# A change to a kernel

A Trainium2 kernel in raw Bass. Each change is traced through the code before it is run; then its result is given, and at the end why.

## The inputs

From the reference program:

~~~python
kernel_name = 'mk_vit_tower_cls_d2_tok_img1024_r4_e57fae'
~~~

The reference program's inputs, by name, type and shape:

~~~text
x: float32 [32, 256, 256, 1]
cls_tok: float32 [1, 1, 256]
L0_tok_Wa: float32 [1024, 1]
L0_tok_ba: float32 [1]
L0_tok_Wd1: float32 [3072, 3]
L0_tok_bd1: float32 [3]
L0_tok_Wd2: float32 [12288, 3]
L0_tok_bd2: float32 [3]
L0_tok_Wd3: float32 [49152, 3]
L0_tok_bd3: float32 [3]
L0_attn_wq: float32 [1024, 256]
L0_attn_wk: float32 [256, 256]
L0_attn_wv: float32 [256, 256]
L0_attn_wo: float32 [256, 1024]
L0_attn_q_norm_w: float32 [1024]
L0_attn_k_norm_w: float32 [256]
L0_ffn_weight: float8_e4m3fn [256, 256]
L0_ffn_weight_scale: float32 []
L0_ffn_bias: float32 [256]
L1_attn_w_qkv: float32 [768, 256]
L1_attn_w_proj: float32 [256, 256]
L1_attn_b_proj: float32 [256]
L1_attn_q_gamma: float32 [16]
L1_attn_q_beta: float32 [16]
L1_attn_k_gamma: float32 [16]
L1_attn_k_beta: float32 [16]
L1_ffn_w_gate: float32 [8, 256]
L1_ffn_w1: float32 [8, 256, 128]
L1_ffn_w2: float32 [8, 128, 256]
L1_ffn_w3: float32 [8, 256, 128]
L1_ffn_sw1: float32 [256, 256]
L1_ffn_sw2: float32 [256, 256]
L1_ffn_sw3: float32 [256, 256]
L1_ffn_expert_bias: float32 [8]
~~~

## The kernel

This version passes the check below. Parts that the changes do not touch are left out, as marked.

~~~python
from contextlib import ExitStack
from itertools import chain
import numpy as np
import concourse.bass as bass
from concourse import mybir
ALU = mybir.AluOpType
ACT = mybir.ActivationFunctionType
F32 = mybir.dt.float32
BF16 = mybir.dt.bfloat16
U8 = mybir.dt.uint8
I32 = mybir.dt.int32
AX_X = mybir.AxisListType.X
ABSMAX = bass.bass_isa.ReduceOp.absmax
P = 128
NB = 32
T = 257
TP = T + 1
C = 2
TT = 86
TILES = [(0, 86), (86, 86), (172, 85)]
H = 16
KV = 4
WINDOW = 128
NE = 8
HID = 128
NCOL = NB * 3
# ... lines 27 to 32 left out
MASKED = -1e30
SLOPES = [float(np.float32(np.float32(2.0 ** (-8.0 / H)) ** np.float32(n + 1))) for n in range(H)]
class Signal:
    def __init__(self, sem, per):
        self.sem, self.per = sem, per
    def at(self, i, k):
        return i * self.per + k
class Chain:
    def __init__(self, eng, signal, i):
        self.eng, self.sem, self.per, self.i, self.n = eng, signal.sem, signal.per, i, 0
    def mark(self, ins):
        self.n += 1
        ins.then_inc(self.sem, 1)
    def sync(self):
        self.eng.wait_ge(self.sem, self.i * self.per + self.n)
    def step(self, ins):
        self.mark(ins)
        self.sync()
    def end(self):
        assert self.n == self.per, (self.n, self.per)
SPAN_A, SPAN_B, SPAN_C = 1.0, 1.0, 0.8
STRETCHES = {"token": 20, "first": 34, "att0": 44, "middle": 45, "att1": 40, "last": 14}
def stretches(name, part):
    n = 0
    for _ in part:
        n += 1
        yield
    assert n == STRETCHES[name], (name, n)
# ... lines 61 to 76 left out
    def part(name, i):
        return name, parts[name](i)
    def a_round(i):
        weave(part("att0", i), (SPAN_B, [part("middle", i - 1)]),
              (SPAN_C, [part("last", i - 2), part("token", i + 1)]))
        weave(part("att1", i - 1), (SPAN_A, [part("first", i + 1)]))
# ... lines 83 to 97 left out
    def __init__(self, n, src, work, banks, signal):
        self.src, (self.cen, self.csq, self.small, self.xn) = src, work
        self.mean_bank, self.var_bank = banks
        self.src_ready = signal(f"h{n}_ready", 1)
        self.mean_done = signal(f"mean{n}_done", 1)
        self.centred = signal(f"centred{n}", 1)
        self.squared = signal(f"squared{n}", 1)
        self.root_done = signal(f"root{n}_done", 1)
        self.root_wide = signal(f"root{n}_wide", 1)
        self.done = signal(f"norm{n}_done", 1)
def build_tower(nc, a, out):
    with ExitStack() as ctx:
        def sb(name, shape, dt=F32):
            return ctx.enter_context(nc.sbuf_tensor("t_" + name, shape, dt))
        def sem(name):
            return ctx.enter_context(nc.semaphore(name))
        def signal(name, per):
            return Signal(sem(name), per)
        PS = ctx.enter_context(nc.psum_tensor("PS", [P, 8, 512], F32))
        loads = []
        def table(name, shape, dt=F32):
            t = sb(name, shape, dt)
            loads.append((t, a[name]))
            return t
# ... lines 122 to 180 left out
        h1 = sb("h1", [P, C, T])
        h2 = sb("h2", [P, C, T])
        h3 = sb("h3", [P, C, T])
        def work(name):
            return (sb("cen" + name, [P, C, T]), sb("csq" + name, [P, C, TP]), sb("small" + name, [TT, 4, 3]),
                    sb("xn" + name, [P, C, T]))
        works = [work(name) for name in "ab"]
        norms = [Norm(0, h0, works[0], (7, 4), signal), Norm(1, h1, works[1], (4, 5), signal),
                 Norm(2, h2, works[1], (4, 5), signal), Norm(3, h3, works[0], (6, 7), signal)]
        n0, n1, n2, n3 = norms
        qk = sb("qk", [P, 16, TP])
        sq = sb("sq", [P, 12, TP])
# ... lines 193 to 206 left out
        fq = qkb[:, 2:4, :]
        u1 = sb("u1", [P, 4, T])
        amax = u1[:, 0:2, :]
        sq1 = sb("sq1", [P, 4, TP])
        rsin = sq[:, 8:12, 0:T]
        root32 = sb("root32", [32, T])
        root1 = sb("root1", [TT, 4, 3, 32])
        qr = sb("qr", [P, 4, T])
        km = sb("km", [P, 4, 256])
        q1b = qkb[:, 0:2, :]
# ... lines 217 to 230 left out
        gate_in = rec[:, 0:C * T].rearrange("p (c t) -> p c t", c=C)
        hh = n3.cen
        osb = sb("osb", [TT, 3, 256])
        lg = sb("lg", [TT, NCOL, NE])
# ... lines 235 to 311 left out
        z_ready = signal("z_ready", 4)
        sums1 = signal("sums1", 1)
        rz_ready = signal("rz_ready", 1)
        rz_wide = signal("rz_wide", 4)
        y1_ready = signal("y1_ready", 4)
        proj1_done = signal("proj1_done", 1)
        gates = signal("gates", 1)
        gates_kept = signal("gates_kept", 2)
        gate_done = signal("gate_done", 2)
        gate_copied = signal("gate_copied", 2)
        value_done = signal("value_done", 2)
        hh_ready = signal("hh_ready", 2)
        out_tok = signal("out_tok", 3)
        out_copied = signal("out_copied", 3)
        out_stored = sem("out_stored")
        def inside(host, at, shape):
            names = " ".join("abcd"[:len(shape)])
            sizes = {"abcd"[n]: shape[n] for n in range(len(shape))}
            return host[0:TT, at:at + int(np.prod(shape))].rearrange(f"p ({names}) -> p {names}", **sizes)
        qkf = qk[:, :, :].rearrange("p n t -> p (n t)")
        sqf = sq[:, :, :].rearrange("p n t -> p (n t)")
        y0f = y0[:, :, :].rearrange("p n t -> p (n t)")
        N8 = NCOL * NE
        prob = inside(att, 0, [NCOL, NE])
        rt = inside(att, N8, [NCOL, NE])
        rk = inside(att, 2 * N8, [NCOL, NE])
        onehot = inside(att, 3 * N8, [NCOL, 2, NE])
        group = inside(sqf, 0, [NCOL, 2, NE])
        ge = inside(qkf, 0, [NCOL * 2, NE])
        g4 = inside(qkf, 2 * N8, [3, NCOL, 4])
        oh = inside(sqf, 2 * N8, [8, 64])
        ohw = inside(sqf, 2 * N8 + 512, [8, 64])
        he = inside(y0f, 0, [8, HID])
        hs = inside(y0f, 1024, [8, HID])
        u1f = u1[:, :, :].rearrange("p n t -> p (n t)")
        oht = u1f[0:64, 0:8 * TT]
        r1 = u1f[0:TT, 8 * TT:8 * TT + NCOL]
        weight = inside(u1f, 8 * TT + NCOL, [NCOL, 2])
        cnt = sb("cnt", [P, NE])
        offs = sb("offs", [TT, NE])
        u8sb = [t[0:NE, :, :].rearrange("p c n -> p (c n)").rearrange("p (g n) -> p g n", g=NE)
                for t in (wqk1, sw13)]
        ew1 = wq0
        ew3 = wo0[:, :, :].rearrange("p (c a) n -> p c (a n)", c=C)
        ew2 = biasf[:, :].bitcast(F32)[:, 0:NE * 256]\
            .rearrange("p (g n) -> p g n", g=NE)
        images_done = sem("images_done")
        experts_loaded = sem("experts_loaded")
        u64 = h1[0:64, 0, 0:2 * HID]
        acct = h2[0:64, 0, 0:HID]
        accT = h0[:, 0, 0:64]
        r8 = osb[0:8, 0, :]
        table_hidden = signal("table_hidden", 1)
        hidden_copied = sem("hidden_copied")
        u64_loaded = sem("u64_loaded")
        pairs_stored = sem("pairs_stored")
        pair_dram = nc.dram_tensor("pair_hidden", (NE, NE, 2, HID), F32, kind="Internal").ap()
        counts_ready = sem("counts_ready")
        counts_summed = sem("counts_summed")
        onehots_ready = signal("onehots_ready", 1)
        onehots_turned = signal("onehots_turned", 1)
        turned_copied = signal("turned_copied", 1)
        routed_up = signal("routed_up", 1)
        routed_tanh = signal("routed_tanh", 1)
        routed_h = signal("routed_h", 1)
        routed_added = signal("routed_added", 1)
        acc_copied = sem("acc_copied")
        acc_turned = sem("acc_turned")
        accT_ready = sem("accT_ready")
        routed_out = sem("routed_out")
        rows_loaded = sem("rows_loaded")
        rows_ready = sem("rows_ready")
        rows_stored = sem("rows_stored")
        tail_chain = sem("tail_chain")
        SETUP_DVE = 48
        SETUP_ACT = 4
        ROUNDS = NCOL // 4
        def wait_next(eng, count, signal):
            eng.reg_add(count, count, 1)
            eng.wait_ge(tables_loaded, 16 * len(loads))
            eng.wait_ge(signal.sem, count)
        block = ctx.enter_context(nc.Block())
        @block.sync
        def _(sp):
            for t, src in loads:
                sp.dma_start(t if isinstance(t, bass.AP) else t[:], src).then_inc(tables_loaded, 16)
            with sp.Fori(0, NB) as i:
                sp.wait_ge(image_read.sem, image_read.at(i, 1))
                sp.dma_start(img[:, :], a["x"][bass.ds(i, 1), :, :].rearrange("a p n -> (a p) n"))\
                    .then_inc(image_loaded, 16)
            sp.wait_ge(images_done, 1)
            sp.dma_start(ew1[:, :, :], a["ew1"]).then_inc(experts_loaded, 16)
            sp.dma_start(ew3, a["ew3"].rearrange("p c n -> p c n")).then_inc(experts_loaded, 16)
            sp.dma_start(ew2, a["ew2"]).then_inc(experts_loaded, 16)
            sp.wait_ge(hidden_copied, 2)
            for s in range(2):
                sp.dma_start(pair_dram[:, :, s, :], u8sb[s]).then_inc(pairs_stored, 16)
            sp.wait_ge(pairs_stored, 32)
            sp.dma_start(u64[:, :], pair_dram.rearrange("e g s n -> (e g) (s n)")).then_inc(u64_loaded, 16)
            sp.wait_ge(out_stored, 32 * NB + 32)
            sp.dma_start(r8, out[NB - 1, 0:8, :]).then_inc(rows_loaded, 16)
            sp.wait_ge(rows_ready, 1)
            sp.dma_start(out[NB - 1, 0:8, :], r8).then_inc(rows_stored, 16)
            sp.wait_ge(rows_stored, 16)
        @block.gpsimd
        def _(pool):
            G = nc.gpsimd
            n_ln = pool.alloc_register("n_ln")
            pool.reg_mov(n_ln, 0)
            def nothing(name, count=None):
                def part(i):
                    for _ in range(count or STRETCHES[name]):
                        yield
                return part
            def analyse(i):
                ch = Chain(pool, chain_pool, i)
                pool.wait_ge(image_loaded, i * 16 + 16)
                pool.wait_ge(rec_ready.sem, rec_ready.at(i, 1))
                x0 = img[:, :]
                rows = 8
                for lev in range(3):
                    n = [128, 32, 8][lev]
                    half = rows // 2
                    v = x0.rearrange("p (n e) -> p n e", e=2)
                    lo, hi = lohi[:, 0, 0:2 * n], lohi[:, 1, 0:2 * n]
                    ch.mark(G.tensor_tensor(lo, v[:, :, 0], v[:, :, 1], op=ALU.add))
                    sub = G.tensor_tensor(hi, v[:, :, 0], v[:, :, 1], op=ALU.subtract)
                    if lev == 0:
                        sub.then_inc(image_read.sem, 1)
                        ch.sync()
                        pool.wait_ge(image_read.sem, image_read.at(i, 2))
                    else:
                        ch.step(sub)
                    c0 = [0, 384, 480][lev]
# ... lines 446 to 448 left out
                    def sub_of(t, at):
                        return t[:, at:at + n].rearrange("p (r n) -> p r n", r=half)
# ... lines 451 to 454 left out
                    if lev < 2:
                        ch.step(av)
                    else:
                        av.then_inc(bands_ready.sem, 1)
                    x0 = avg[:, a0:a0 + n]
# ... lines 460 to 462 left out
            pool.reg_mov(n_factors, 0)
            n_steps = pool.alloc_register("n_steps")
            pool.reg_mov(n_steps, 0)
            marked = [0]
            def mark(ins):
                ins.then_inc(pool_steps, 1)
                marked[0] += 1
            def sync():
                pool.reg_add(n_steps, n_steps, marked[0])
                marked[0] = 0
                pool.wait_ge(tables_loaded, 16 * len(loads))
                pool.wait_ge(pool_steps, n_steps)
            def step(ins):
                mark(ins)
                sync()
            def first(i):
                yield from nothing("", 2)(i)
                yield from nothing("", 5)(i)
                if isinstance(i, int) and i < 2:
                    analyse(i + 1)
                for n in range(10):
                    if n not in (0, 8):
                        into = sq[:, 0 if n < 8 else 8, :]
                        pool.wait_ge(qk0_squared.sem, qk0_squared.at(i, n + 1))
                        add = G.tensor_tensor(into, into, sq[:, n, :], op=ALU.add)
                        if n < 9:
                            step(add)
                        else:
                            add.then_inc(squares_added.sem, 1)
                    yield
                yield from nothing("", 17)(i)
            def token(i):
# ... lines 495 to 499 left out
                for k, (c0, n, rows, at) in enumerate([(480, 8, 1, 0), (384, 32, 2, 8), (0, 128, 4, 40)]):
                    cur = rec[:, at:at + n].rearrange("p (r n) -> p r n", r=rows)
                    def band(s):
                        return coef[:, c0 + s * n:c0 + (s + 1) * n]
                    def weighed(s):
                        return syn[2][:, s * n:(s + 1) * n] if s < 2 else syn[3][:, 0:n]
                    lo = syn[0][:, 0:2 * n].rearrange("p (r e n) -> p r e n", r=rows, e=2)
                    hi = syn[1][:, 0:2 * n].rearrange("p (r e n) -> p r e n", r=rows, e=2)
# ... lines 508 to 522 left out
                    if k < 2:
                        step(odd)
                    else:
                        odd.then_inc(rec_ready.sem, 1)
                    yield
                yield
                yield
            def att1(i):
                yield from nothing("", 10)(i)
                if not (isinstance(i, int) and i + 3 >= NB):
                    analyse(i + 3)
                yield from nothing("", STRETCHES["att1"] - 10)(i)
            def middle(i):
                yield from nothing("", 5)(i)
                wait_next(pool, n_ln, n1.done)
                pool.partition_all_reduce(amax, n1.xn[:, :, :], P, ABSMAX).then_inc(absmax_done.sem, 1)
                yield from nothing("", STRETCHES["middle"] - 5)(i)
            schedule(pool, {"token": token, "first": first, "att0": nothing("att0"), "middle": middle,
                            "att1": att1, "last": nothing("last")})
        @block.tensor
        def _(pe):
            def mm(o, l, r, start=True, stop=True, loose=False):
                return pe.matmul(o, l, r, start=start, stop=stop, skip_group_check=loose)
            pe.wait_ge(tables_loaded, 16 * len(loads))
# ... lines 547 to 572 left out
            def token(i):
                for _ in range(10):
                    yield
                pe.wait_ge(dots_ready.sem, dots_ready.at(i, 1))
                mm(PS[:, 6, 0:10], ones[:, :], dots[:, :]).then_inc(logits_summed.sem, 1)
                yield
                pe.wait_ge(logits_shifted.sem, logits_shifted.at(i, 1))
                for _ in range(9):
                    yield
            def first(i):
                wait_next(pe, n_rec, rec_ready)
                for r in range(8):
# ... lines 585 to 640 left out
            def att0(i):
                def score(h):
                    j, g = h // 2, h // 4
                    if h >= 2:
                        pe.wait_ge(biased0.sem, biased0.at(i, h - 1))
                    for t in range(3):
                        (q0, qn), c0 = QR0[t], QC0[t]
                        o = PS[0:TT, h % 2, c0:c0 + qn]
                        mm(o, qk[:, 8 + 4 * (h % 2) + g, t * TT:(t + 1) * TT], qk[:, j, q0:q0 + qn], True, False)
                        m = mm(o, identb[:, h:h + 1].broadcast_to([P, TT]), shift0[:, q0:q0 + qn], False, True)
                    m.then_inc(scores0.sem, 1)
# ... lines 652 to 701 left out
                yield
                pe.wait_ge(n1.src_ready.sem, n1.src_ready.at(i, 1))
                yield
            def middle(i):
# ... lines 706 to 758 left out
                for n in range(4):
# ... lines 760 to 762 left out
                    else:
                        pe.wait_ge(qk1_normed.sem, qk1_normed.at(i, n + 3))
                    mm(PS[:, 4 + n % 2, 0:T], rotate[:, :], u1[:, n, :]).then_inc(qk1_turned.sem, 1)
                    yield
                yield
                pe.wait_ge(sin_done.sem, sin_done.at(i, 4))
                pe.wait_ge(last_ready.sem, last_ready.at(i, 1))
                for c in range(C):
                    m = mm(PS[0:H, 4, 0:T], qlast[:, c, :], qr[:, 2 + c, :], c == 0, c == C - 1)
                m.then_inc(rough_last.sem, 1)
                for t in range(2):
                    for c in range(C):
                        m = mm(PS[:, 5, H * t:H * t + H], qr[:, c, t * P:(t + 1) * P], klast[:, c, :],
                               c == 0, c == C - 1)
                m.then_inc(rough_last.sem, 1)
                yield
                pe.wait_ge(q1b_ready.sem, q1b_ready.at(i, 1))
                for h in range(H):
                    if h >= 2:
                        pe.wait_ge(rowmax1.sem, rowmax1.at(i, h - 1))
                    else:
                        pe.wait_ge(last_max.sem, last_max.at(i, h + 1))
                    pe.wait_ge(kmb_ready.sem, kmb_ready.at(i, h + 1))
# ... lines 786 to 797 left out
                for c in range(C):
                    mm(PS[0:H, 5, 0:T], klast[:, c, :], qr[:, c, :], c == 0, False)
                mm(PS[0:H, 5, 0:T], identb[:, :], shift1[:, :], False, True)
                pe.wait_ge(slast_ready.sem, slast_ready.at(i, 1))
                for t in range(2):
                    for c in range(C):
                        mm(PS[:, 4, H * t:H * t + H], qr[:, 2 + c, t * P:(t + 1) * P], qlast[:, c, :],
                           c == 0, False)
                    m = mm(PS[:, 4, H * t:H * t + H], onesb[:, :], slast[:, :], False, True)
                m.then_inc(last_scores.sem, 1)
                yield
                pe.wait_ge(last_probs.sem, last_probs.at(i, 2))
                yield
            def att1(i):
                def context(g):
# ... lines 813 to 816 left out
                    for t in range(2):
                        for h in heads:
                            k = 32 * (h % 4)
                            mm(PS[k:k + 32, 2 + g % 2, 0:256], v1x[:, t, h, :], pr1[:, h % 8, t, :], t == 0,
                               False, loose=True)
                        for h in heads:
                            k = 32 * (h % 4)
                            mm(PS[k:k + 32, 2 + g % 2, 256:257], v1x[:, t, h, :], pqlast[:, t, h:h + 1], False,
                               False, loose=True)
                    mm(PS[:, 2 + g % 2, 0:T], vlast[:, 4 * g:4 * g + 4, :], pklast[:, :], False, True,
                       loose=True).then_inc(pv1.sem, 1)
                for h in range(H):
                    c = h // 8
# ... lines 830 to 832 left out
                    for t in range(2):
                        o = PS[:, h % 2, 256 * t:256 * t + 256]
                        mm(o, km[:, h % 4, t * P:(t + 1) * P], qr[:, c, 0:256], True, False)
                        m = mm(o, identb[:, h:h + 1].broadcast_to([P, P]), shift1[:, 0:256], False, True)
                    m.then_inc(scores1.sem, 1)
                    yield
# ... lines 839 to 849 left out
                for n in range(4):
# ... lines 851 to 853 left out
                    if n >= 1:
                        yield
                        pe.wait_ge(y1_ready.sem, y1_ready.at(i, n))
                        for c in range(C):
                            mm(PS[:, 2 + c, 0:T], wp1[:, n - 1, c * P:(c + 1) * P], zz[:, n - 1, :], n == 1,
                               False, loose=True)
                yield
                pe.wait_ge(y1_ready.sem, y1_ready.at(i, 4))
                for c in range(C):
                    m = mm(PS[:, 2 + c, 0:T], wp1[:, 3, c * P:(c + 1) * P], zz[:, 3, :], False, True, loose=True)
                m.then_inc(proj1_done.sem, 1)
                yield
                pe.wait_ge(n3.src_ready.sem, n3.src_ready.at(i, 1))
                yield
            def last(i):
# ... lines 869 to 875 left out
                for n in range(2):
# ... lines 877 to 882 left out
                    if n:
                        pe.wait_ge(hh_ready.sem, hh_ready.at(i, 1))
                    else:
                        pe.wait_ge(gates_kept.sem, gates_kept.at(i, 2))
                    for c in range(C):
                        m = mm(PS[:, 7, 0:T], sw13[:, c, (2 + n) * P:(3 + n) * P], n3.xn[:, c, :],
                               c == 0, c == C - 1)
                    m.then_inc(value_done.sem, 1)
                    yield
                pe.wait_ge(gate_copied.sem, gate_copied.at(i, 2))
                pe.wait_ge(hh_ready.sem, hh_ready.at(i, 2))
                for t, (t0, tn) in enumerate(TILES):
                    bank = 6 + t % 2
                    if t == 2:
                        pe.wait_ge(out_copied.sem, out_copied.at(i, 1))
                    for c in range(C):
                        mm(PS[0:tn, bank, 0:256], hh[:, c, t0:t0 + tn], sw2[:, c, :], c == 0, False, loose=True)
                    for c in range(C):
                        m = mm(PS[0:tn, bank, c * P:(c + 1) * P], h3[:, c, t0:t0 + tn], ident[:, :],
                               False, c == C - 1, loose=True)
                    m.then_inc(out_tok.sem, 1)
                    yield
                pe.wait_ge(out_copied.sem, out_copied.at(i, 3))
                yield
            schedule(pe, {"token": token, "first": first, "att0": att0, "middle": middle, "att1": att1, "last": last})
            pe.wait_ge(gates_kept.sem, gates_kept.at(NB - 1, 2))
            pe.transpose(PS[0:64, 0, 0:P], ident[:, 0:64], ident[:, :]).then_inc(images_done, 1)
            pe.wait_ge(experts_loaded, 48)
            for s, w in enumerate((ew1, ew3)):
                for b in range(2):
                    for c in range(C):
                        m = mm(PS[0:8, 2 * s + b, 0:512], n3.xn[:, c, 0:8], w[:, c, 512 * b:512 * (b + 1)],
                               c == 0, c == C - 1)
            m.then_inc(table_hidden.sem, 1)
            pe.wait_ge(counts_ready, 1)
            mm(PS[:, 4, 0:NE], ones[0:TT, :], cnt[0:TT, :]).then_inc(counts_summed, 1)
            pe.wait_ge(u64_loaded, 16)
            pe.wait_ge(hidden_copied, 2)
            n_onehots = pe.alloc_register("n_onehots")
            pe.reg_mov(n_onehots, 0)
            with pe.Fori(0, ROUNDS) as r:
                wait_next(pe, n_onehots, onehots_ready)
                for n in range(8):
                    m = pe.transpose(PS[0:64, 4 + n // 4, (n % 4) * TT:(n % 4 + 1) * TT], ohw[:, n, :],
                                     ident[0:TT, 0:TT])
                m.then_inc(onehots_turned.sem, 1)
                pe.wait_ge(turned_copied.sem, turned_copied.at(r, 1))
                for n in range(8):
                    m = mm(PS[0:TT, n // 2, 256 * (n % 2):256 * (n % 2) + 256], oht[:, n * TT:(n + 1) * TT],
                           u64[:, :])
                m.then_inc(routed_up.sem, 1)
                pe.wait_ge(routed_h.sem, routed_h.at(r, 1))
                for n in range(8):
                    m = mm(PS[0:64, 6, 0:HID], oh[:, n, :], hs[:, n, :], n == 0, n == 7)
                m.then_inc(routed_added.sem, 1)
            pe.wait_ge(acc_copied, ROUNDS + 1)
            pe.transpose(PS[:, 4, 0:64], acct[:, :], ident[0:64, 0:64]).then_inc(acc_turned, 1)
            pe.wait_ge(accT_ready, 1)
            turned = accT[:, :].rearrange("p (e g) -> p g e", g=NE)
            for g in range(NE):
                m = mm(PS[0:8, 5, 0:256], turned[:, g, :], ew2[:, g, :], g == 0, g == NE - 1)
            m.then_inc(routed_out, 1)
        @block.scalar
        def _(act):
            A = nc.scalar.activation
            act.wait_ge(tables_loaded, 16 * len(loads))
            A(h0[:, :, 0:1], clst[:, :].rearrange("p (c a) -> p c a", a=1), ACT.Copy).then_inc(act_setup, 1)
            A(osb[0:1, 0, 0:4], ident[0:1, 0:4], ACT.Copy).then_inc(out_stored, 32)
            A(gb1[:, 0:1], gb1[:, 0:1], ACT.Copy, scale=0.25).then_inc(act_setup, 1)
            A(gb1[:, 2:3], gb1[:, 2:3], ACT.Copy, scale=0.25).then_inc(act_setup, 1)
            A(qkw0[:, 0:8], qkw0[:, 0:8], ACT.Copy, scale=0.125).then_inc(act_setup, 1)
            act.wait_ge(act_setup, SETUP_ACT)
            act.wait_ge(dve_setup, SETUP_DVE)
            def idle(n):
                for _ in range(n):
                    yield
            def layernorm(nm, i):
                yield
                act.wait_ge(nm.centred.sem, nm.centred.at(i, 1))
                A(nm.csq[:, :, 0:T], nm.cen[:, :, :], ACT.Square).then_inc(nm.squared.sem, 1)
                yield
                yield
                yield
                yield
            def token(i):
                yield from idle(11)
                act.wait_ge(logits_shifted.sem, logits_shifted.at(i, 1))
                A(e10[:, :], z10[:, :], ACT.Exp).then_inc(weights_exp.sem, 1)
                yield from idle(9)
            def first(i):
                yield
                act.wait_ge(rec_turned.sem, rec_turned.at(i, 1))
# ... lines 975 to 982 left out
                for n in range(10):
                    act.wait_ge(qk0_proj.sem, qk0_proj.at(i, n + 1))
                    if n < 8:
                        A(qk[:, n, 0:T], PS[:, 4 + n % 3, 0:T], ACT.Copy)
                    else:
                        for half in range(2):
                            g, src = 2 * (n - 8) + half, PS[64 * half:64 * half + 64, 4 + n % 3, 0:T]
# ... lines 990 to 1013 left out
                def prob0(h):
                    act.wait_ge(biased0.sem, biased0.at(i, h + 1))
                    if h >= 6:
                        act.wait_ge(sums0.sem, sums0.at(i, (h - 6) // 4 + 1))
                    A(pr0[:, h % 6, :], pre[:, h % 2, :], ACT.Exp).then_inc(probs0.sem, 1)
# ... lines 1019 to 1031 left out
            def middle(i):
                yield from layernorm(n1, i)
                yield from idle(6)
                yield from layernorm(n2, i)
                for n in range(4):
                    act.wait_ge(qk1_proj.sem, qk1_proj.at(i, n + 1))
                    A(u1[:, n, :], PS[:, 4 + n % 2, 0:T], ACT.Copy, scale=gb1[:, n // 2:n // 2 + 1])
                    A(sq1[:, n, 0:T], PS[:, 4 + n % 2, 0:T], ACT.Square).then_inc(qk1_squared.sem, 1)
                    yield
# ... lines 1041 to 1047 left out
                for n in range(4):
                    act.wait_ge(qk1_normed.sem, qk1_normed.at(i, n + 1))
                    A(u1[:, n, :], u1[:, n, :], ACT.Identity, bias=gb1[:, 2 + n // 2:3 + n // 2])\
                        .then_inc(qk1_beta.sem, 1)
                    yield
                yield from idle(3)
                act.wait_ge(rope_done.sem, rope_done.at(i, 4))
                A(q1b[:, :, :], qr[:, 0:2, :], ACT.Copy).then_inc(q1b_ready.sem, 1)
                yield
                yield
# ... lines 1058 to 1068 left out
                def keep(g):
                    act.wait_ge(pv1.sem, pv1.at(i, g + 1))
                    A(zz[:, g, :], PS[:, 2 + g % 2, 0:T], ACT.Copy).then_inc(z_ready.sem, 1)
# ... lines 1072 to 1117 left out
        def _(dve):
            V = nc.vector
            n_setup = [0]
            def setup(ins):
                n_setup[0] += 1
                ins.then_inc(dve_setup, 1)
            def settled():
                dve.wait_ge(dve_setup, n_setup[0])
# ... lines 1126 to 1181 left out
            def over(row, n):
                return row.unsqueeze(1).broadcast_to([P, n, T])
            def idle(n):
                for _ in range(n):
                    yield
            n_due = dve.alloc_register("n_due")
            dve.reg_mov(n_due, 0)
            def root(ch, y, v, w, x, sums, eps, done):
                wait_next(dve, n_due, roots_due)
                ch.step(V.tensor_scalar(v, sums, eps, None, ALU.add))
                ch.step(V.tensor_scalar(y.bitcast(I32), v.bitcast(I32), -0.5, 1597463007.0, ALU.mult, ALU.add))
                for n in range(3):
                    ch.step(V.scalar_tensor_tensor(w, v, -0.5, y, ALU.mult, ALU.mult))
                    ch.step(V.tensor_tensor(x, w, y, op=ALU.mult))
                    y_next = V.scalar_tensor_tensor(y, x, 1.5, y, ALU.add, ALU.mult)
                    if n < 2:
                        ch.step(y_next)
                    else:
                        y_next.then_inc(done.sem, 1)
# ... lines 1201 to 1213 left out
            def token(i):
# ... lines 1215 to 1245 left out
                yield from idle(8)
            def first(i):
                ch = Chain(dve, chain_a, i)
                yield from idle(2)
# ... lines 1250 to 1274 left out
            def att0(i):
                def bias(h):
                    dve.wait_ge(scores0.sem, scores0.at(i, h + 1))
                    if h >= 2:
                        dve.wait_ge(probs0.sem, probs0.at(i, h - 1))
                    V.scalar_tensor_tensor(pre[:, h % 2, :], relm[:, :], SLOPES[h], PS[0:TT, h % 2, 0:W0],
                                           ALU.mult, ALU.add).then_inc(biased0.sem, 1)
                def scale(j):
                    dve.wait_ge(rsum_wide.sem, rsum_wide.at(i, j + 1))
                    V.tensor_tensor(y0[:, j, :], y0[:, j, :], PS[:, j % 2, 0:T], op=ALU.mult)\
                        .then_inc(y0_ready.sem, 1)
# ... lines 1286 to 1300 left out
                dve.wait_ge(wo0_done.sem, wo0_done.at(i, 1))
                V.tensor_tensor(h1[:, :, :], h0[:, :, :], PS[:, 2:4, 0:T], op=ALU.add).then_inc(n1.src_ready.sem, 1)
                yield
                yield
            def middle(i):
# ... lines 1306 to 1347 left out
                for n in range(4):
                    dve.wait_ge(qk1_turned.sem, qk1_turned.at(i, n + 1))
                    V.tensor_tensor(rsin[:, n, :], PS[:, 4 + n % 2, 0:T], sinT[:, :], op=ALU.mult)\
                        .then_inc(sin_done.sem, 1)
                    ch.step(V.tensor_tensor(qr[:, n, :], u1[:, n, :], cosT[:, :], op=ALU.mult))
                    dve.wait_ge(sin_done.sem, sin_done.at(i, n + 1))
                    V.tensor_tensor(qr[:, n, :], qr[:, n, :], rsin[:, n, :], op=ALU.add).then_inc(rope_done.sem, 1)
                    yield
                dve.wait_ge(rope_done.sem, rope_done.at(i, 4))
                ch.mark(V.tensor_tensor(qlast[:, :, :], headmask[:, :, :],
                                        qr[:, 0:2, 256:257].broadcast_to([P, C, H]), op=ALU.mult))
                V.tensor_tensor(klast[:, :, :], headmask[:, :, :], qr[:, 2:4, 256:257].broadcast_to([P, C, H]),
                                op=ALU.mult).then_inc(last_ready.sem, 1)
                yield
                def rough_keys(h):
                    V.tensor_scalar(kmb[:, h % 4, :], qr[:, 2 + h // 8, 0:256], headmask[:, h // 8, h:h + 1], None,
                                    ALU.mult).then_inc(kmb_ready.sem, 1)
                rough_keys(0)
# ... lines 1366 to 1385 left out
                dve.wait_ge(shift1_ready.sem, shift1_ready.at(i, 2))
                V.tensor_tensor(slast[:, :], identb[:, :], shift1[:, 256:257].broadcast_to([P, H]), op=ALU.mult)\
                    .then_inc(slast_ready.sem, 1)
                yield
# ... lines 1390 to 1392 left out
            def att1(i):
                def scale(n):
                    dve.wait_ge(rz_wide.sem, rz_wide.at(i, n + 1))
                    V.tensor_tensor(zz[:, n, :], zz[:, n, :], PS[:, n % 2, 0:T], op=ALU.mult)\
                        .then_inc(y1_ready.sem, 1)
                def keys(h):
                    if h >= 4:
                        dve.wait_ge(scores1.sem, scores1.at(i, h - 3))
                    c = h // 8
                    V.tensor_scalar(km[:, h % 4, :], qr[:, 2 + c, 0:256], headmask[:, c, h:h + 1], None,
                                    ALU.mult).then_inc(km_ready.sem, 1)
                dve.wait_ge(rope_done.sem, rope_done.at(i, 4))
# ... lines 1405 to 1418 left out
                dve.wait_ge(proj1_done.sem, proj1_done.at(i, 1))
                V.tensor_tensor(h3[:, :, :], h2[:, :, :], PS[:, 2:4, 0:T], op=ALU.add).then_inc(n3.src_ready.sem, 1)
                yield
                yield
            def last(i):
# ... lines 1424 to 1442 left out
                yield from idle(4)
            schedule(dve, {"token": token, "first": first, "att0": att0, "middle": middle, "att1": att1, "last": last})
            steps = [0]
            def mark(ins):
                steps[0] += 1
                ins.then_inc(tail_chain, 1)
            def step(ins):
                mark(ins)
                dve.wait_ge(tail_chain, steps[0])
            def per_expert(x):
                return x.unsqueeze(2).broadcast_to([TT, NCOL, NE])
            dve.wait_ge(gates_kept.sem, gates_kept.at(NB - 1, 2))
            step(V.tensor_reduce(r1[:, :], lg[:, :, :], axis=AX_X, op=ALU.max))
# ... lines 1456 to 1460 left out
            step(V.tensor_tensor(prob[:, :, :], prob[:, :, :], per_expert(r1[:, :]), op=ALU.mult))
            step(V.tensor_tensor(rt[:, :, :], prob[:, :, :], ebias[0:TT, :].unsqueeze(1)
                                 .broadcast_to([TT, NCOL, NE]), op=ALU.add))
            s2 = rt[:, :, :].rearrange("p n (g e) -> p n g e", e=2)
            gs, beat, tmp = g4[:, 0], g4[:, 1], g4[:, 2]
            step(V.tensor_tensor(gs, s2[:, :, :, 0], s2[:, :, :, 1], op=ALU.add))
            step(V.memset(beat, 0.0))
            def rank(score, count, scratch, width):
                for k in range(width):
                    for lo, hi, op in ((0, k, ALU.is_gt), (k + 1, width, ALU.is_ge)):
                        if lo < hi:
                            rival = score[:, :, k:k + 1].broadcast_to([TT, NCOL, hi - lo])
                            step(V.tensor_tensor(scratch[:, :, lo:hi], rival, score[:, :, lo:hi], op=op))
                            step(V.tensor_tensor(count[:, :, lo:hi], count[:, :, lo:hi], scratch[:, :, lo:hi],
                                                 op=ALU.add))
            rank(gs, beat, tmp, 4)
            step(V.tensor_scalar(tmp, beat, 1.5, None, ALU.is_lt))
            step(V.tensor_scalar(beat, tmp, -MASKED, MASKED, ALU.mult, ALU.add))
            for e in range(2):
                step(V.tensor_tensor(s2[:, :, :, e], s2[:, :, :, e], tmp, op=ALU.mult))
                step(V.tensor_tensor(s2[:, :, :, e], s2[:, :, :, e], beat, op=ALU.add))
            step(V.memset(rk[:, :, :], 0.0))
            scratch = ge[:, 0:NCOL, :]
            rank(rt, rk, scratch, NE)
            for s in range(2):
                step(V.tensor_scalar(onehot[:, :, s, :], rk[:, :, :], float(s), None, ALU.is_equal))
                step(V.tensor_tensor(scratch, onehot[:, :, s, :], prob[:, :, :], op=ALU.mult))
                step(V.tensor_reduce(weight[:, :, s:s + 1], scratch, axis=AX_X, op=ALU.add))
                step(V.tensor_tensor(onehot[:, :, s, :], onehot[:, :, s, :], per_expert(valid[:, :]), op=ALU.mult))
            step(V.tensor_tensor(scratch, onehot[:, :, 0, :], onehot[:, :, 1, :], op=ALU.add))
            V.tensor_reduce(cnt[0:TT, :], scratch.rearrange("p n e -> p e n"), axis=AX_X, op=ALU.add)\
                .then_inc(counts_ready, 1)
            dve.wait_ge(counts_summed, 1)
            step(V.tensor_copy(offs[:, :], PS[0:TT, 4, 0:NE]))
            for e in range(1, NE):
                step(V.tensor_tensor(offs[:, e:e + 1], offs[:, e:e + 1], offs[:, e - 1:e], op=ALU.add))
            flat = pos[:, :, :].rearrange("p n s -> p (n s)").unsqueeze(2).broadcast_to([TT, NCOL * 2, NE])
            step(V.tensor_tensor(ge[:, :, :], flat, offs[:, :].unsqueeze(1).broadcast_to([TT, NCOL * 2, NE]),
                                 op=ALU.is_lt))
            gr = group[:, :, :, :].rearrange("p n s g -> p (n s) g")
            step(V.tensor_copy(gr[:, :, 0:1], ge[:, :, 0:1]))
            step(V.tensor_tensor(gr[:, :, 1:NE], ge[:, :, 1:NE], ge[:, :, 0:NE - 1], op=ALU.subtract))
            V.memset(acct[:, :], 0.0).then_inc(acc_copied, 1)
            n_steps = steps[0]
            ONES = onehot[:, :, :, :].rearrange("p n s e -> p (n s) e")
            WGT = weight[:, :, :].rearrange("p n s -> p (n s)")
            with dve.Fori(0, ROUNDS) as r:
                tail = n_steps
                o4 = oh[:, :, :].rearrange("p n (e g) -> p n e g", g=NE)
                at = bass.ds(r * 8, 8)
                V.tensor_tensor(o4, ONES[:, at, :].unsqueeze(3).broadcast_to([TT, 8, NE, NE]),
                                gr[:, at, :].unsqueeze(2).broadcast_to([TT, 8, NE, NE]), op=ALU.mult)\
                    .then_inc(tail_chain, 1)
                dve.wait_ge(tail_chain, r * 2 + (tail + 1))
                V.tensor_tensor(ohw[:, :, :], oh[:, :, :], WGT[:, at].unsqueeze(2).broadcast_to([TT, 8, 64]),
                                op=ALU.mult).then_inc(onehots_ready.sem, 1)
                dve.wait_ge(onehots_turned.sem, onehots_turned.at(r, 1))
                V.tensor_copy(oht[:, :].rearrange("p (b n) -> p b n", b=2), PS[0:64, 4:6, 0:4 * TT])\
                    .then_inc(turned_copied.sem, 1)
                dve.wait_ge(routed_tanh.sem, routed_tanh.at(r, 1))
                up = PS[0:TT, 0:4, :].rearrange("p b (n s d) -> p (b n) s d", n=2, s=2)
                V.scalar_tensor_tensor(he[:, :, :], he[:, :, :], 1.0, up[:, :, 0, :], ALU.add, ALU.mult)\
                    .then_inc(tail_chain, 1)
                dve.wait_ge(tail_chain, r * 2 + (tail + 2))
                V.scalar_tensor_tensor(hs[:, :, :], he[:, :, :], 0.5, up[:, :, 1, :], ALU.mult, ALU.mult)\
                    .then_inc(routed_h.sem, 1)
                dve.wait_ge(routed_added.sem, routed_added.at(r, 1))
                dve.wait_ge(acc_copied, r + 1)
                V.tensor_tensor(acct[:, :], acct[:, :], PS[0:64, 6, 0:HID], op=ALU.add).then_inc(acc_copied, 1)
            dve.wait_ge(acc_turned, 1)
            V.tensor_copy(accT[:, :], PS[:, 4, 0:64]).then_inc(accT_ready, 1)
            dve.wait_ge(routed_out, 1)
            dve.wait_ge(rows_loaded, 16)
            V.tensor_tensor(r8, r8, PS[0:8, 5, 0:256], op=ALU.add).then_inc(rows_ready, 1)
def tables():
    k = np.arange(P)
    t = {"ident": np.eye(P, dtype=np.float32)}
    t["block8"] = (k[:, None] // 16 == np.arange(8)[None, :]).astype(np.float32) / 16
    hd = np.arange(H)
    t["headmask"] = (hd == 8 * np.arange(C)[None, :, None] + k[:, None, None] // 16).astype(np.float32)
    col = np.arange(32)
    sel = (col[None, :] == np.arange(4)[:, None]) | (col[None, :] >= 4)
    t["sumsel"] = np.tile(sel.astype(np.float32)[None], (P, 1, 1))
    head = 2 * np.arange(8)[:, None] + (k[None, :] >= 64)
    t["sumback"] = (k[:, None, None] == 32 * (head % 4) + head // 4).astype(np.float32)
    own = hd[None, None, :] == 4 * np.arange(4)[None, :, None] + k[:, None, None] // 32
    t["collect"] = (own & (k[:, None, None] % 32 == 16)).astype(np.float32)
    tile_head = 8 * np.arange(4)[None, :, None] + k[None, None, :] // 16
    t["expand"] = (np.arange(32)[:, None, None] == tile_head).astype(np.float32)
    t["spread"] = own.transpose(2, 1, 0).astype(np.float32)
    rot = np.zeros((P, P), np.float32)
    for m in range(P):
        if m % 16 < 8:
            rot[m + 8, m] = -1.0
        else:
            rot[m - 8, m] = 1.0
    t["rotate"] = rot
    freq = np.float32(1.0) / np.float32(10000.0) ** (np.arange(8, dtype=np.float32) / np.float32(8))
    ang = (np.arange(T, dtype=np.float32)[None, :] * freq[k % 8][:, None]).astype(np.float32)
    t["cosT"], t["sinT"] = np.cos(ang).astype(np.float32), np.sin(ang).astype(np.float32)
# ... lines 1561 to 1577 left out
    t["dscale"] = np.tile(1 / level, (P, 1)).astype(np.float32)
    t["wscale"] = np.tile(1 / level ** 2, (P, 1)).astype(np.float32)
    return t
def blocks(x, rows, cols):
    lead = x.shape[:-2]
    n = len(lead)
    y = x.reshape(*lead, 32, rows, 4, cols)
    return y.transpose(*range(n), n + 2, n, n + 1, n + 3).reshape(*lead, P, rows * cols)
def halves(w):
    return w.reshape(C, P, -1).transpose(1, 0, 2)
def layout(d):
# ... lines 1589 to 1596 left out
    r["w8"] = halves(d["L0_ffn_weight"].view(np.uint8).T)
    r["w8s"] = np.broadcast_to(d["L0_ffn_weight_scale"].reshape(1, 1), (P, 1))
    r["b8"] = d["L0_ffn_bias"].reshape(C, P).T
    r["wqk1"] = halves(d["L1_attn_w_qkv"][0:512].T)
# ... lines 1601 to 1605 left out
    r["gb1"] = np.stack([np.tile(d["L1_attn_" + n], 8) for n in ("q_gamma", "k_gamma", "q_beta", "k_beta")], 1)
# ... lines 1607 to 1609 left out
    for n, name in (("ew1", "L1_ffn_w1"), ("ew3", "L1_ffn_w3")):
        r[n] = halves(d[name].transpose(1, 0, 2).reshape(256, NE * HID))
    r["ew2"] = d["L1_ffn_w2"].transpose(1, 0, 2)
    r["ebias"] = np.tile(d["L1_ffn_expert_bias"][None], (P, 1))
# ... lines 1614 to 1618 left out
    wa = blocks(d["L0_tok_Wa"].reshape(32, 32), 1, 8)
    parts.append(np.broadcast_to(wa[:, None, :], (P, 3, 8)))
    r["wdet"] = np.concatenate(parts, 2)
    bias = np.concatenate([d["L0_tok_" + n] for n in ("bd1", "bd2", "bd3", "ba")])
    r["dbias"] = np.tile(bias[None], (P, 1))
    return r
def kernel(**inputs):
    import concourse.bacc as bacc
    from concourse.bass_utils import run_bass_kernel_spmd
    nc = bacc.Bacc("TRN2", target_bir_lowering=False, num_devices=1)
    data = layout({k: np.asarray(v) for k, v in inputs.items()})
    data.update(tables())
    arrays = {f"in_{k}": np.ascontiguousarray(v) for k, v in data.items()}
    aps = {k: nc.dram_tensor(f"in_{k}", arrays[f"in_{k}"].shape, mybir.dt.from_np(arrays[f"in_{k}"].dtype),
                             kind="ExternalInput").ap() for k in data}
    out = nc.dram_tensor("out_tokens", (NB, T, 256), F32, kind="ExternalOutput").ap()
# ... lines 1635 to 1638 left out
~~~

## The check

Each version is built for the chip and then run in the instruction-level simulator with its race detector on. The run must end, and the outputs must be finite and agree with the reference within bounds. A version can fail by a data race, a semaphore race, a deadlock, NaN or inf, wrong values, a read of memory that it has not written, or a refusal by the build. The simulator fills memory that was never written with NaN and refuses most reads of bytes that still belong to an earlier tile. The race detector takes semaphore waits and drains, with what follows from them, as order. Queue order serves between TensorE's matmuls and transposes, except in the row-tile case below; on another engine it does not order a compute instruction's write after an earlier compute instruction's read, whatever the distance. It also counts as data races, when nothing orders them, two engines on one PSUM bank and 32-partition quadrant, reads included; two matmuls from different row tiles of one tiling mode into one bank and quadrant; and two Pool instructions in which different Q7 cores both read or both write the same 16 partitions, the cores being counted from each operand's start partition. A wait on an engine's compute instruction covers its earlier compute instructions. Most reads of SBUF or PSUM bytes last written under another tensor's name are refused, padding included.

## Change 1, to the kernel above

~~~diff
--- before.py
+++ after.py
@@ -339,12 +339,13 @@
         group = inside(sqf, 0, [NCOL, 2, NE])
         ge = inside(qkf, 0, [NCOL * 2, NE])
         g4 = inside(qkf, 2 * N8, [3, NCOL, 4])
-        oh = inside(sqf, 2 * N8, [8, 64])
-        ohw = inside(sqf, 2 * N8 + 512, [8, 64])
+        flat = [t[:, :, :].rearrange("p n t -> p (n t)") for t in (h3, n1.cen, u1, qr)]
+        oh = [inside(sqf, 2 * N8, [8, 64]), inside(flat[0], 0, [8, 64])]
+        ohw = [inside(sqf, 2 * N8 + 512, [8, 64]), inside(flat[1], 0, [8, 64])]
         he = inside(y0f, 0, [8, HID])
         hs = inside(y0f, 1024, [8, HID])
-        u1f = u1[:, :, :].rearrange("p n t -> p (n t)")
-        oht = u1f[0:64, 0:8 * TT]
+        u1f = flat[2]
+        oht = [t[:, 0:8 * TT] for t in flat[2:4]]
         r1 = u1f[0:TT, 8 * TT:8 * TT + NCOL]
         weight = inside(u1f, 8 * TT + NCOL, [NCOL, 2])
         cnt = sb("cnt", [P, NE])
@@ -357,12 +358,13 @@
             .rearrange("p (g n) -> p g n", g=NE)
         images_done = sem("images_done")
         experts_loaded = sem("experts_loaded")
-        u64 = h1[0:64, 0, 0:2 * HID]
+        u64 = h1[:, 0, 0:2 * HID]
         acct = h2[0:64, 0, 0:HID]
         accT = h0[:, 0, 0:64]
         r8 = osb[0:8, 0, :]
         table_hidden = signal("table_hidden", 1)
         hidden_copied = sem("hidden_copied")
+        rows_cleared = sem("rows_cleared")
         u64_loaded = sem("u64_loaded")
         pairs_stored = sem("pairs_stored")
         pair_dram = nc.dram_tensor("pair_hidden", (NE, NE, 2, HID), F32, kind="Internal").ap()
@@ -407,7 +409,7 @@
             for s in range(2):
                 sp.dma_start(pair_dram[:, :, s, :], u8sb[s]).then_inc(pairs_stored, 16)
             sp.wait_ge(pairs_stored, 32)
-            sp.dma_start(u64[:, :], pair_dram.rearrange("e g s n -> (e g) (s n)")).then_inc(u64_loaded, 16)
+            sp.dma_start(u64[0:64, :], pair_dram.rearrange("e g s n -> (e g) (s n)")).then_inc(u64_loaded, 16)
             sp.wait_ge(out_stored, 32 * NB + 32)
             sp.dma_start(r8, out[NB - 1, 0:8, :]).then_inc(rows_loaded, 16)
             sp.wait_ge(rows_ready, 1)
@@ -917,24 +919,34 @@
             pe.wait_ge(counts_ready, 1)
             mm(PS[:, 4, 0:NE], ones[0:TT, :], cnt[0:TT, :]).then_inc(counts_summed, 1)
             pe.wait_ge(u64_loaded, 16)
+            pe.wait_ge(rows_cleared, 3)
             pe.wait_ge(hidden_copied, 2)
             n_onehots = pe.alloc_register("n_onehots")
             pe.reg_mov(n_onehots, 0)
-            with pe.Fori(0, ROUNDS) as r:
+            def turn_round(k):
                 wait_next(pe, n_onehots, onehots_ready)
                 for n in range(8):
-                    m = pe.transpose(PS[0:64, 4 + n // 4, (n % 4) * TT:(n % 4 + 1) * TT], ohw[:, n, :],
+                    m = pe.transpose(PS[0:64, 4 + n // 4, (n % 4) * TT:(n % 4 + 1) * TT], ohw[k][:, n, :],
                                      ident[0:TT, 0:TT])
                 m.then_inc(onehots_turned.sem, 1)
+            def routed_round(r, k, more):
                 pe.wait_ge(turned_copied.sem, turned_copied.at(r, 1))
                 for n in range(8):
-                    m = mm(PS[0:TT, n // 2, 256 * (n % 2):256 * (n % 2) + 256], oht[:, n * TT:(n + 1) * TT],
+                    m = mm(PS[0:TT, n // 2, 256 * (n % 2):256 * (n % 2) + 256], oht[k][:, n * TT:(n + 1) * TT],
                            u64[:, :])
                 m.then_inc(routed_up.sem, 1)
+                if more:
+                    turn_round(1 - k)
                 pe.wait_ge(routed_h.sem, routed_h.at(r, 1))
                 for n in range(8):
-                    m = mm(PS[0:64, 6, 0:HID], oh[:, n, :], hs[:, n, :], n == 0, n == 7)
+                    m = mm(PS[0:64, 6, 0:HID], oh[k][:, n, :], hs[:, n, :], n == 0, n == 7)
                 m.then_inc(routed_added.sem, 1)
+            turn_round(0)
+            with pe.Fori(0, ROUNDS // 2 - 1) as pair:
+                for k in range(2):
+                    routed_round(pair * 2 + k, k, True)
+            for k in range(2):
+                routed_round(ROUNDS - 2 + k, k, k == 0)
             pe.wait_ge(acc_copied, ROUNDS + 1)
             pe.transpose(PS[:, 4, 0:64], acct[:, :], ident[0:64, 0:64]).then_inc(acc_turned, 1)
             pe.wait_ge(accT_ready, 1)
@@ -1504,29 +1516,43 @@
             n_steps = steps[0]
             ONES = onehot[:, :, :, :].rearrange("p n s e -> p (n s) e")
             WGT = weight[:, :, :].rearrange("p n s -> p (n s)")
-            with dve.Fori(0, ROUNDS) as r:
-                tail = n_steps
-                o4 = oh[:, :, :].rearrange("p n (e g) -> p n e g", g=NE)
+            for t in (u64, *oht):
+                V.memset(t[64:P, :], 0.0).then_inc(rows_cleared, 1)
+            def one_hots(r, k):
                 at = bass.ds(r * 8, 8)
+                o4 = oh[k][:, :, :].rearrange("p n (e g) -> p n e g", g=NE)
                 V.tensor_tensor(o4, ONES[:, at, :].unsqueeze(3).broadcast_to([TT, 8, NE, NE]),
                                 gr[:, at, :].unsqueeze(2).broadcast_to([TT, 8, NE, NE]), op=ALU.mult)\
                     .then_inc(tail_chain, 1)
-                dve.wait_ge(tail_chain, r * 2 + (tail + 1))
-                V.tensor_tensor(ohw[:, :, :], oh[:, :, :], WGT[:, at].unsqueeze(2).broadcast_to([TT, 8, 64]),
+                dve.wait_ge(tail_chain, r * 2 + n_steps)
+                V.tensor_tensor(ohw[k][:, :, :], oh[k][:, :, :], WGT[:, at].unsqueeze(2).broadcast_to([TT, 8, 64]),
                                 op=ALU.mult).then_inc(onehots_ready.sem, 1)
+            def copy_turned(r, k):
                 dve.wait_ge(onehots_turned.sem, onehots_turned.at(r, 1))
-                V.tensor_copy(oht[:, :].rearrange("p (b n) -> p b n", b=2), PS[0:64, 4:6, 0:4 * TT])\
+                V.tensor_copy(oht[k][0:64, :].rearrange("p (b n) -> p b n", b=2), PS[0:64, 4:6, 0:4 * TT])\
                     .then_inc(turned_copied.sem, 1)
+            def routed_round(r, k, more):
+                if more:
+                    one_hots(r + 1, 1 - k)
+                    copy_turned(r + 1, 1 - k)
                 dve.wait_ge(routed_tanh.sem, routed_tanh.at(r, 1))
                 up = PS[0:TT, 0:4, :].rearrange("p b (n s d) -> p (b n) s d", n=2, s=2)
                 V.scalar_tensor_tensor(he[:, :, :], he[:, :, :], 1.0, up[:, :, 0, :], ALU.add, ALU.mult)\
                     .then_inc(tail_chain, 1)
-                dve.wait_ge(tail_chain, r * 2 + (tail + 2))
+                dve.wait_ge(tail_chain, r * 2 + (n_steps + (3 if more else 2)))
                 V.scalar_tensor_tensor(hs[:, :, :], he[:, :, :], 0.5, up[:, :, 1, :], ALU.mult, ALU.mult)\
                     .then_inc(routed_h.sem, 1)
                 dve.wait_ge(routed_added.sem, routed_added.at(r, 1))
                 dve.wait_ge(acc_copied, r + 1)
                 V.tensor_tensor(acct[:, :], acct[:, :], PS[0:64, 6, 0:HID], op=ALU.add).then_inc(acc_copied, 1)
+            n_steps += 1
+            one_hots(0, 0)
+            copy_turned(0, 0)
+            with dve.Fori(0, ROUNDS // 2 - 1) as pair:
+                for k in range(2):
+                    routed_round(pair * 2 + k, k, True)
+            for k in range(2):
+                routed_round(ROUNDS - 2 + k, k, k == 0)
             dve.wait_ge(acc_turned, 1)
             V.tensor_copy(accT[:, :], PS[:, 4, 0:64]).then_inc(accT_ready, 1)
             dve.wait_ge(routed_out, 1)
~~~

### Trace

1. The diff, hunk by hunk.
- Hunk 1: `oh`, `ohw`, `oht` become pairs. Second copies sit in `h3`, `n1.cen` and `qr`. `oht` grows from 64 to 128 partitions.
- Hunk 2: `u64` grows to 128 partitions of `h1`; new semaphore `rows_cleared`.
- Hunk 3: the DMA targets `u64[0:64, :]`.
- Hunk 4 (TensorE): `wait_ge(rows_cleared, 3)`; the loop is split into `turn_round` and `routed_round`, 11 pairs plus two static rounds; banks 0 to 3, 4 to 5, 6.
- Hunk 5 (VectorE): three memsets of partitions 64:128; `one_hots`, `copy_turned`, `routed_round`; `n_steps += 1`; new `tail_chain` thresholds.

2. Shapes. `ROUNDS = 96 // 4 = 24`, so `Fori(0, 11)` gives rounds 0 to 21, then 22 (`more` true) and 23 (`more` false). `h3` and `n1.cen` hold 2·257 = 514 elements per partition and 512 are used. `u1` and `qr` hold 4·257 = 1028; `oht` uses 8·86 = 688. `r1` is at 688:784 and `weight` at 784:976, clear of the memset on `u1f[64:128, 0:688]`. No new tensor is allocated; all four hosts are F32 SBUF tensors addressed under their own names.

3. Is `tail_chain` counted right? Let S be `steps[0]` after the static steps, so the semaphore stands at S. `n_steps += 1` comes after the definitions but before every call, so the functions see S+1.
- `one_hots(0, 0)`: the `o4` write brings S+1; the wait is 0 + S+1.
- Round 0: `one_hots(1, 1)` brings S+2; the wait is 2 + S+1 = S+3. These disagree.

The formula `r * 2 + n_steps` with n_steps = S+1 gives S+1 for r = 0 and S+3 for r = 1. The increments issued before the r = 1 wait are the `o4` write of round 0 and the `o4` write of round 1. The `he` update of round 0 is issued later, after `copy_turned(1, 1)` and `wait_ge(routed_tanh...)`. The count reachable at that point is S+2.

4. Is S miscounted? In the passing code `n_steps = steps[0]` and the first wait is `tail + 1` after one increment, so the semaphore is at `steps[0]` on entry. The `acct` memset increments `acc_copied`, the three new memsets increment `rows_cleared`, and the `cnt` reduce increments `counts_ready`. None adds to `tail_chain`. The `ohw` write increments `onehots_ready`, the copy `turned_copied`. S stands.

5. The other threshold as a cross-check. In round 0, after the `he` update the count would be S+3 (o4 of round 0, o4 of round 1, he of round 0). The wait is `0 + n_steps + 3` = S+4 with n_steps = S+1. With n_steps = S it would be S+3, which matches. For `one_hots(r, ...)` with r ≥ 1 the increments are r+1 `o4` writes and r−1 `he` updates, total S + 2r, which matches `r * 2 + n_steps` with n_steps = S. In the last round: 24 + 24 = 48 increments, and `46 + n_steps + 2` = S+48 again with n_steps = S. For r = 0 the needed value is S+1, which matches only n_steps = S+1. So the increment `n_steps += 1` fits the first call alone, and the diff contains no line that takes it back after `one_hots(0, 0)`. The lines following are `copy_turned(0, 0)` and the `Fori`. Every later threshold is one too high.

6. Can another engine supply the missing increment? The printed increments of `tail_chain` are all in the VectorE block: `mark`, the `o4` write, the `he` update. The passing loop's waits, `r * 2 + tail + 1` and `+ 2`, account for exactly two increments per round, both from VectorE. The ScalarE tail (lines 1072 to 1117) is left out; the passing count leaves no per-round room for an increment there. The steps in lines 1456 to 1460 are left out too, and any `step` there is already within `steps[0]`.

7. Does the run reach that wait? The path up to it, by hand.
- Memsets: VectorE writes `h1[64:128, 0, 0:256]`, `u1f[64:128]` and `qr[64:128]`. Earlier TensorE readers of `u1` and `qr` precede the `counts_summed` matmul, which VectorE waits on before the memsets, and a wait on an engine's compute instruction covers its earlier compute instructions. ScalarE's reads of `qr` and `u1` precede its signals that the later stages wait on (`q1b_ready`, `qk1_beta`). VectorE's own reads are covered by the `step` waits on `tail_chain`. Pool's write of `amax` signals `absmax_done`; its waiter is left out.
- The DMA writes `h1` partitions 0:64, the memset 64:128: disjoint bytes.
- `one_hots(0, 0)` passes its wait at S+1 and raises `onehots_ready` to 1.
- TensorE passes `rows_cleared >= 3`, and `turn_round(0)` waits for count 1, writes `PS[0:64, 4:6]`, and raises `onehots_turned` to 1. VectorE's earlier read of bank 4 (`offs` copy) is a `step` that precedes the `ohw` write, so that order holds.
- `copy_turned(0, 0)` waits for `at(0, 1)` = 1 and raises `turned_copied` to 1.
- TensorE round 0: eight matmuls with K = 128, `oht[0]` rows 0:64 from the copy and 64:128 from the memset, `u64` from DMA and memset. All bytes read were written, and the zero rows add nothing.
- VectorE `one_hots(1, 1)` writes `h3[0:86, 0:512]`. TensorE's last read of `h3` in `last` precedes the `counts_summed` matmul, so this write is ordered.

Nothing on this path fails by the printed lines.

8. The stop. VectorE blocks at `dve.wait_ge(tail_chain, r * 2 + n_steps)` needing S+3 with the semaphore at S+2. The `ohw[1]` write behind it never issues, so `onehots_ready` stays at 1. TensorE, in `turn_round(1)`, waits for count 2. The only next increment, the `he` update, is behind the blocked wait on VectorE's own queue. SyncE ends up at `wait_ge(rows_ready, 1)`. The Trainium skill, "Debugging Trainium Hangs", names an unsatisfiable set of semaphore waits as a usual cause of a hang.

9. Remaining places, briefly. Reuse of `oh[1-k]` in `one_hots(r+1)` follows `wait_ge(routed_added, at(r-1, 1))` of the previous round, which covers TensorE's reads of `oh`, `ohw` and `oht` in that slot. Banks 4 to 5: `turn_round(1-k)` follows the wait on `turned_copied.at(r, 1)`, so the earlier copy has finished. Bank 6: the round r matmuls wait on `routed_h` of round r, issued after round r−1's `acct` add. These lie past the stop in any case.

10. Weighing. The unsatisfiable wait in `one_hots(1, 1)` is certain on every schedule and is met in the first trip of the new loop. The accesses ahead of it, the three memsets and the write into `h3`, are ordered by the `counts_summed` and `rows_cleared` waits; a race from left-out lines is only possible. The forecast is a deadlock in round 0.

Verdict before the run: it deadlocks (chance of passing: 2 in 100).

### Result

The version deadlocked.

~~~text
DeadlockException: Deadlock detected!
simulate(): machine quiescent with 41 timeline(s) still parked — deadlock:
  core 0 I-10054: parked on SemWait { wait: SyncWait { sync_type: semaphore, id: 96, ant_name: Some("barrier_Pool_Activation_PE_DVE_SP_gather"), wait_mode: sem_ge_imm, wait_value: Some(4), wait_reg: None }, receive_overhead_ns: 8 }
  core 0 I-10105: parked on SemWait { wait: SyncWait { sync_type: semaphore, id: 243, ant_name: Some("tail_chain"), wait_mode: sem_ge_reg, wait_value: None, wait_reg: Some("DVE_tmp_9949") }, receive_overhead_ns: 11 }
  core 0 I-115: parked on SemWait { wait: SyncWait { sync_type: semaphore, id: 241, ant_name: Some("rows_ready"), wait_mode: sem_ge_imm, wait_value: Some(1), wait_reg: None }, receive_overhead_ns: 0 }
  core 0 I-5188: parked on SemWait { wait: SyncWait { sync_type: semaphore, id: 229, ant_name: Some("onehots_ready"), wait_mode: sem_ge_reg, wait_value: None, wait_reg: Some("PE_n_onehots") }, receive_overhead_ns: 29 }
[cut]
~~~

## Trying a fix

Step 5 found it: I-10105, parked on `tail_chain`, fits VectorE's wait for S+3 at S+2; `onehots_ready` (I-5188) and `rows_ready` (I-115) follow. The wait value is None and the message is cut. `n_steps` must return to S after `one_hots(0, 0)`, correcting all later thresholds.

~~~diff
--- before.py
+++ after.py
@@ -1548,4 +1548,5 @@
             n_steps += 1
             one_hots(0, 0)
+            n_steps -= 1
             copy_turned(0, 0)
             with dve.Fori(0, ROUNDS // 2 - 1) as pair:
~~~

The first call still waits for S+1; later `one_hots(r, ...)` waits need S+2r and `he` waits S+2r+3, or S+48 in round 23, matching the increments issued. Slot reuse follows `routed_added`, and banks 4 and 5 are guarded by `turned_copied`. The remaining risk is a race at the new hosts `h3`, `n1.cen` and `qr` with left-out readers, which is unlikely after the `counts_summed` wait. Chance of passing: 88 in 100.

The patched version passed the check.

The pass confirms the cause and that the accesses past the stop, the new hosts included, are clean for the checker; the patched version was not run on a chip. It cures the fault: each `tail_chain` threshold equals the issued count, and no overlap is given up. "`n_steps` must return to S" is too strong: the first call could carry its own threshold. The left-out readers of the new hosts could not be traced from the printed lines; for them only the run speaks.

## Why change 1 failed

The rule comes from the code: a wait for more than the increments issued ahead of it is never met when only its own engine supplies them. Before the change each trip of the loop made two increments, and its waits at `tail + 1` and `tail + 2` each followed the increment that they counted. A chip would hang too (not run); the Trainium skill, "Debugging Trainium Hangs", lists unsatisfiable semaphore waits as a usual cause.

The trace in hindsight. The forecast of a deadlock was right, by the right cause. Step 3 decided it, and step 5's cross-check holds and matches the repair. Step 6 rested on the left-out ScalarE tail; the parked `tail_chain` wait settles that no increment arrives from there in time. Step 7 rested on left-out waiters of `absmax_done` and `qk1_beta`, while TensorE's wait on `q1b_ready` is printed; the patched version keeps the three memsets and the `h3` write and passes, which settles those for the checker. Step 9's slot and bank reuse, past the stop in the failing run, was reached and passed unchanged.

To carry over. When a loop is software-pipelined and the opening part of its first trip is peeled off, count the increments issued ahead of each same-engine wait for the peeled call, the first loop trip and the last. An offset added to a variable that the helper functions read at call time shifts every later threshold, not only the first, until it is taken back.
